# A change to a kernel

A Trainium2 kernel in raw Bass. Each change is traced through the code before it is run; then its result is given, and at the end why.

## The inputs

From the reference program:

~~~python
kernel_name = 'mk_adj_preln_d2_adj_r2_0a3ae3'
_drawn_inputs = setup_inputs
def setup_inputs(seed: int=0):
    np.random.seed(seed)
    _w = jnp.asarray
    def _rec_inputs():
        import jax
        import jax.numpy as jnp
        _gk = jax.random.key(seed)
        x = -9.806e-05 + 1 * jax.random.normal(jax.random.fold_in(_gk, 1), (4096, 64), jnp.float32)
        _a = jax.random.bernoulli(jax.random.fold_in(_gk, 2), 0.000976562, (4096, 4096))
        _a = jnp.logical_or(_a, jnp.swapaxes(_a, -1, -2))
        _a = jnp.logical_or(_a, jnp.eye(4096, dtype=bool))
        adj = _a.astype(jnp.int32)
        return (x, adj)
    x, adj = _rec_inputs()
    def _L0_gnn_setup():
        import jax, jax.numpy as jnp
        import numpy as np
        ALPHA = 0.2
        NEG_BIG = -9000000000000000.0
        key = jax.random.key(seed)
        k1, k2, k3, k4, k5 = jax.random.split(key, 5)
        N, M, F_in, F_out = (4096, 4096, 64, 64)
        item_embs = jax.random.normal(k1, (N, F_in), dtype=jnp.float32)
        entity_embs = jax.random.normal(k2, (M, F_in), dtype=jnp.float32)
        adj = jax.random.randint(k3, (N, M), 0, 2, dtype=jnp.int32)
        W = jax.random.normal(k4, (F_in, F_out), dtype=jnp.float32)
        a = jax.random.normal(k5, (2 * F_out, 1), dtype=jnp.float32)
        return {'item_embs': item_embs, 'entity_embs': entity_embs, 'adj': adj, 'W': W, 'a': a}
    _L0_gnn_all = _L0_gnn_setup()
    _L0_gnn_in = {k: v for k, v in _L0_gnn_all.items() if k in ('entity_embs', 'W', 'a')}
    del _L0_gnn_all
    def _L1_gnn_setup():
        import jax, jax.numpy as jnp
        import numpy as np
        N = 8192
        D = 64
        key = jax.random.key(seed)
        kx, ka = jax.random.split(key)
        x = jax.random.normal(kx, (N, D), dtype=jnp.float32)
        adj = jax.random.randint(ka, (N, N), 0, 2, dtype=jnp.int32)
        return {'x': x, 'adj': adj}
    _L1_gnn_all = _L1_gnn_setup()
    _L1_gnn_in = {k: v for k, v in _L1_gnn_all.items() if k in ()}
    del _L1_gnn_all
    return {'x': x, 'adj': adj, 'L0_gnn_entity_embs': _L0_gnn_in['entity_embs'], 'L0_gnn_W': _L0_gnn_in['W'], 'L0_gnn_a': _L0_gnn_in['a']}
def setup_inputs(seed=0):
    import zlib
    import numpy as np
    out = dict(_drawn_inputs(seed))
    spreads = {}
    factors = {}
    for name, (base, spread) in spreads.items():
        noise = np.random.default_rng([zlib.crc32(name.encode()), seed]).standard_normal(out[name].shape)
        drawn = base * np.exp(spread * noise) if base else spread * noise
        out[name] = jnp.asarray(drawn.astype(out[name].dtype))
    for name, factor in factors.items():
        out[name] = (out[name] * factor).astype(out[name].dtype)
    return out
~~~

## The kernel

This version passes the check below. Parts that the changes do not touch are left out, as marked.

~~~python
from contextlib import ExitStack
import concourse.bass as bass
from concourse import mybir
P = 128
F32 = mybir.dt.float32
BF16 = mybir.dt.bfloat16
# ... lines 7 to 12 stand in the diff
ALPHA = 0.2
EPS = 1e-5
HALF = 512
# ... lines 16 to 22 stand in the diff
SHIFT = 13
# ... lines 24 to 44 stand in the diff
    NP = NH // 2
    NT = M // P
    IT = N // P
    NQ = NT // 4
    first = [sum(HALVES[:b]) for b in range(NB + 1)]
    chunk0 = [f * NQ for f in first]
    NC = chunk0[NB]
    NC_STEPS = [NT * m // 2 for m in HALVES]
    start_of = [sum(NC_STEPS[:b]) for b in range(NB + 1)]
    STEPS_ALL = start_of[NB]
    def width(b):
        return HALVES[b] * HALF
# ... lines 57 to 59 left out
    def single(b):
        return HALVES[b] == 1
    def pair(b):
# ... lines 63 to 72 stand in the diff
        return max(b for b in range(NB) if chunk0[b] <= q)
    def step_of(p):
        b = block_of(p)
# ... lines 76 to 84 stand in the diff
    def read_at(b):
        return sum_at(b, NQ - 1) + 1
# ... lines 87 to 99 left out
    with ctx:
        def sb(name, shape, dt):
            return ctx.enter_context(nc.sbuf_tensor(name, shape, dt))
        def ps(name, shape, dt=F32):
# ... lines 104 to 115 stand in the diff
        enta = sb("enta", [P, NT, D + 1], F32)
        h3 = sb("h3", [P, IT, 3 * D], BF16)
        gtab = sb("gtab", [P, NT, KC], BF16)
        num = sb("num", [P, HALF], F32)
        ta = sb("ta", [P, HALF], F32)
        tm = sb("tm", [P, HALF], F32)
        rs = sb("rs", [P, HALF], F32)
        rows = sb("rows", [P, HALF], F32)
        mats = sb("mats", [P, 5, P], F32)
        eyeb = sb("eyeb", [P, P], BF16)
        onesf = sb("onesf", [P, P], F32)
# ... lines 127 to 156 stand in the diff
        pick = mats[:, 3]
        both = mats[:, 4, 0:D]
        four = mats[:, 4, D:D + 32]
        mean2 = mean.rearrange("p (s d) -> p s d", s=2)[:, :, 0]
        inv = rows[D:P]
# ... lines 162 to 196 stand in the diff
        rowp = pa[:, 3]
        def acc2(b):
            return pb[:, (2, 1)[b % 2]]
        dens = pb[:, 0]
# ... lines 201 to 203 left out
        def bank_s(i):
            return (rowp, turned)[i]
# ... lines 206 to 209 left out
        esums = pb[:, 3, 0:4 * (D + 1)]
        def bank_c(p):
            return pa[:, 1] if p == 0 else pb[:, 3]
        ld_w = sem("ld_w")
# ... lines 214 to 221 stand in the diff
        dve_chain = sem("dve_chain")
        pool_chain = sem("pool_chain")
        arep_ready = sem("arep_ready")
        wrow_ps = sem("wrow_ps")
        wrow_sb = sem("wrow_sb")
        w1_sb = sem("w1_sb")
        w8_ready = sem("w8_ready")
        m2_ready = sem("m2_ready")
        m2t_ps = sem("m2t_ps")
# ... lines 231 to 233 left out
        tb_ready = sem("tb_ready")
# ... lines 235 to 248 left out
        s8_ready = sem("s8_ready")
# ... lines 250 to 252 left out
        um_ready = sem("um_ready")
        vb_ready = sem("vb_ready")
# ... lines 255 to 261 stand in the diff
        den_sb = sem("den_sb")
        num_sb = sem("num_sb")
# ... lines 264 to 268 left out
        a_ready = sem("a_ready")
# ... lines 270 to 284 left out
        own_ready = sem("own_ready")
        piece_done = sem("piece_done")
        part_ready = sem("part_ready")
# ... lines 288 to 293 left out
        OWN = [v for v, (p, j) in enumerate(ORDER) if j // 2 == p]
        def own_at(v):
            return PIECE_AT[v] - 3
# ... lines 297 to 303 stand in the diff
            sp.dma_start(xs[:], xt).then_inc(ld_x, 16)
            for p in range(NP):
                sp.wait_ge(out_ready, p + 1)
                sp.dma_start(out[p], yp[:, p, 0:HALF]).then_inc(out_done, 16)
            sp.wait_ge(out_done, 16 * NP)
        @block.gpsimd
        def _(pool):
            g = nc.gpsimd
            steps = [0]
            def link(ins):
                steps[0] += 1
# ... lines 315 to 349 stand in the diff
            def deviations_first(p):
# ... lines 351 to 361 stand in the diff
            pool.wait_ge(esum_sb, 1)
            def third(k, dst):
                return g.tensor_tensor(dst, esp[:, 0], eyef[:, k:k + 1].to_broadcast([P, D + 1]), ALU.mult)
# ... lines 365 to 376 left out
            g.tensor_tensor(esp[:, 1], esp[:, 1], esum[:, 1], ALU.add).then_inc(esp_ready, 1)
            def deviations(b):
                pool.wait_ge(var_sb, b + 1)
                link(g.tensor_scalar(rstd[:], rstd[:], 1.0, EPS, ALU.mult, ALU.add))
                g.tensor_tensor(rstd[:], rstd[:], mhalf[:], ALU.pow).then_inc(rstd_ready, 1)
# ... lines 382 to 402 stand in the diff
                    if w < PIECES and n == own_at(w):
                        own(w)
            for w in OWN[4:6]:
                own(w)
            deviations(NP - 1)
            for w in OWN[6:]:
                own(w)
        @block.scalar
# ... lines 411 to 431 stand in the diff
            def sums_out(b):
                act.wait_ge(pv_done, start_of[b + 1])
                if single(b):
                    if b == 0:
                        act.wait_ge(esp_ready, 1)
                    sc.copy((tm, rs)[b][:], dens).then_inc(den_sb, 2)
                    sc.copy((ta, num)[b][:], acc2(b)).then_inc(num_sb, 2)
# ... lines 439 to 465 left out
            def normed_again(b):
# ... lines 467 to 469 left out
                for c in range(SUB):
                    for s in range(2):
                        k = c * 2 + s
                        e = sc.activation(hh[:, s * SUB + c], turned[:, k * D:(k + 1) * D], ACT.Copy,
                                          scale=rstd[:, k:k + 1])
                e.then_inc(hh_ready, 1)
            def highs(b):
                hh, at = natural(b)
                act.wait_ge(hh_ready, b + 1)
                sc.copy(h3[:, at, 0:D], hh).then_inc(hi_ready, 1)
            def middles(b):
                hh, at = natural(b)
                act.wait_ge(rest_ready, b + 1)
# ... lines 483 to 489 stand in the diff
                sc.activation(h0[:, p], bank_n(p), ACT.Relu).then_inc(x0_relu, 1)
# ... lines 491 to 507 left out
            sc.copy(ta[:, 0:4 * (D + 1)], esums).then_inc(esum_sb, 1)
# ... lines 509 to 523 stand in the diff
                if b >= 1 and jt == 1:
# ... lines 525 to 556 left out
        def _(dve):
            v = nc.vector
            steps = [0]
            def link(ins):
                steps[0] += 1
                ins.then_inc(dve_chain, 1)
                dve.wait_ge(dve_chain, steps[0])
            def normed(p):
                dve.wait_ge(rstd0_ps, p + 1)
                dve.wait_ge(x0_relu, p + 1)
                v.tensor_tensor(h0[:, p], h0[:, p], bank_n(p), ALU.mult).then_inc(h0_ready, 1)
            dve.wait_ge(ld_w, 32)
# ... lines 569 to 580 stand in the diff
            dve.wait_ge(lim_ps, 1)
            link(v.tensor_copy(lim[:, 0:2], turned[:, 3 * P:3 * P + 2]))
            link(v.tensor_tensor(lim[:, 2:3], lim[:, 0:1], lim[:, 1:2], ALU.add))
# ... lines 584 to 589 left out
            link(v.tensor_tensor(kq[:, 3], kq[:, 0], kq[:, 2], ALU.subtract))
            link(v.tensor_scalar(kq[:, 1], kq[:, 3], 0.5, float(STEPS), ALU.add, ALU.mult))
            link(v.tensor_scalar(kq[:, 0], kq[:, 1], ROUND, None, ALU.add))
# ... lines 593 to 608 stand in the diff
                sums = pa[:, k:k + HALVES[b]].rearrange("p k i -> p (k i)").bitcast(I32)
                dve.wait_ge(g_done, (b + 1) * NQ)
                if b >= 1:
                    dve.wait_ge(gt_ps, first[b])
                link(v.tensor_scalar(gmax[:, 0:W], sums, wk[:], None, ALU.min))
                v.scalar_tensor_tensor(out=gmax[:, 0:W], in0=sums, scalar=2.0 ** -23 / SHIFT, in1=gmax[:, 0:W],
                                       op0=ALU.mult, op1=ALU.add).then_inc(gmax_ready, 1)
            def largest(b, h):
                i = h - first[b]
                dve.wait_ge(gt_ps, h + 1)
                v.tensor_reduce(um[:, i * SUB:(i + 1) * SUB], bank_t(i).rearrange("p (c k) -> p c k", k=P),
                                X, ALU.max).then_inc(um_ready, 1)
            def shifts(b):
# ... lines 622 to 655 stand in the diff
                else:
                    dve.wait_ge(den_sb, 2 * (b + 2))
                    link(v.tensor_tensor(inv, inv, rs[D:P], ALU.add))
# ... lines 659 to 674 left out
            def normed_again(b):
# ... lines 676 to 679 left out
                v.tensor_tensor(hh.rearrange("p (s c) d -> p c s d", s=m),
                                turned.rearrange("p (c s d) -> p c s d", c=SUB, d=D)[:, :, s:s + m],
                                rstd[:].rearrange("p (c s) -> p c s", s=2)[:, :, s:s + m].unsqueeze(3).to_broadcast(
                                    [P, SUB, m, D]), ALU.mult).then_inc(hh_ready, 1)
            def rests(b):
                hh, at = natural(b)
                dve.wait_ge(hi_ready, b + 1)
                v.tensor_tensor(hh, hh, h3[:, at, 0:D], ALU.subtract).then_inc(rest_ready, 1)
            def lasts(b):
                hh, at = natural(b)
                dve.wait_ge(mid_ready, b + 1)
                v.tensor_tensor(h3[:, at, 2 * D:3 * D], hh, h3[:, at, D:2 * D], ALU.subtract).then_inc(h_ready, 1)
            def add_part(k):
# ... lines 693 to 706 stand in the diff
                W = width(b)
# ... lines 708 to 727 stand in the diff
                        inverses(b - 2)
# ... lines 729 to 742 left out
                if b + 1 < NB:
# ... lines 744 to 748 left out
                    if jt == SHIFTS[b]:
# ... lines 750 to 756 stand in the diff
            normed_again(NP - 1)
            rests(NP - 1)
            lasts(NP - 1)
            for p in range(NP):
                dve.wait_ge(piece_done, 26 + 2 * p)
                v.scalar_tensor_tensor(out=yp[:, p, 0:HALF], in0=gather(24 + 2 * p), scalar=-1.0, in1=xs[:, p],
                                       op0=ALU.add, op1=ALU.add).then_inc(out_ready, 1)
        @block.tensor
        def _(pe):
# ... lines 766 to 772 stand in the diff
                    pe.wait_ge(var0_sb, p)
                if p >= 2:
                    pe.wait_ge(vx_ready, 1)
                for c in range(SUB):
                    at = (p * SUB + c) * 2
                    mm = t.matmul(rowp[:, at:at + 2], sq0[:, p, c * P:(c + 1) * P], mean2, start=True, stop=True)
                mm.then_inc(var0_ps, 1)
            def deviation(p):
                pe.wait_ge(sd_ready, p + 1)
                pe.wait_ge(x0_relu, p + 1)
                for c in range(SUB):
                    for s in range(2):
                        k = s * SUB + c
                        mm = t.matmul(bank_n(p)[s * D:(s + 1) * D, c * P:(c + 1) * P],
# ... lines 787 to 789 left out
            def s_rows(p):
# ... lines 791 to 801 left out
                for i in range(2):
                    s = i * D
                    t.matmul(bank_s(i), w8[s:s + D], h0[s:s + D, p], start=True, stop=True).then_inc(srow_ps, 1)
            def s_cols(p):
                pe.wait_ge(h0_ready, 1 if p == 0 else NP)
                for c in range(SUB):
                    at = (p * SUB + c) * 2
                    mm = t.matmul(bank_c(p)[:, at:at + 2], h0[:, p, c * P:(c + 1) * P], w8s[:], start=True, stop=True)
                mm.then_inc(s8c_ps, 1)
# ... lines 811 to 817 stand in the diff
                    pe.wait_ge(gmax_ready, b)
# ... lines 819 to 827 stand in the diff
                i = h - first[b]
                pe.wait_ge(gmax_ready, b + 1)
                pe.wait_ge(s8_ready, 2 * (pair(b) + 1))
                if b >= 1:
                    pe.wait_ge(um_ready, first[b])
                for c in range(SUB):
                    mm = t.transpose(bank_t(i)[:, c * P:(c + 1) * P],
                                     gmax[:, i * HALF + c * P:i * HALF + (c + 1) * P], eyef)
                mm.then_inc(gt_ps, 1)
            def v_rows(b, h):
                i = h - first[b]
                pe.wait_ge(vb_ready, b + 1)
                pe.wait_ge(eyeb_ready, 1)
                pe.wait_ge(um_ready, first[b + 1])
                if b == 1:
                    pe.wait_ge(vx_ready, 1)
# ... lines 844 to 850 stand in the diff
                pe.wait_ge(esp_ready, 1)
                pe.wait_ge(lone_ready, b + 1)
                r = lone[:, cols(b)].rearrange("p (s i) -> p s i", i=HALF)
# ... lines 854 to 859 left out
            def combined():
                pe.wait_ge(den_sb, 4)
                pe.wait_ge(vx_ready, first[3])
                for s in range(2):
                    at = D + 32 * s
                    mm = t.matmul(turned[at:at + 32], four, (tm, rs)[s][:], start=True, stop=True, tile_position=(0, at))
# ... lines 866 to 882 left out
            def variance_again(b):
                pe.wait_ge(sq_ready, b + 1)
                pe.wait_ge(relu_ready, b + 1)
                for c in range(SUB):
                    mm = t.matmul(rowp[:, 2 * c:2 * c + 2], tm[:, c * P:(c + 1) * P], mean2, start=True, stop=True)
                mm.then_inc(var_ps, 1)
                for c in range(SUB):
                    mm = t.transpose(turned[:, c * P:(c + 1) * P], ta[:, c * P:(c + 1) * P], eyef)
                mm.then_inc(hn_ps, 1)
            def neighbours(v, i):
# ... lines 893 to 906 stand in the diff
                        pe.wait_ge(part_ready, VISITS.index(v - 1) + 1)
# ... lines 908 to 911 left out
                for k in range(3):
                    for s in range(2):
                        mm = t.matmul(gather(v)[s * D:(s + 1) * D, :], h3[:, jt, k * D:(k + 1) * D],
# ... lines 915 to 918 left out
                if i == SUB - 1:
                    mm.then_inc(piece_done, 1)
            def column_sums(places):
                for k in places:
                    mm = t.matmul(esums, onesf[:], enta[:, 4 * k:4 * k + 4].rearrange("p t d -> p (t d)"),
                                  start=(k == 0), stop=(k == NT // 4 - 1))
                if NT // 4 - 1 in places:
                    mm.then_inc(esum_ps, 1)
            def centred_first(p):
                if p == 3:
                    pe.wait_ge(esum_sb, 1)
                t.matmul(bank_n(p), centre, xs[:, p], start=True, stop=True).then_inc(x0_ps, 1)
            pe.wait_ge(ld_eye, 16)
            pe.wait_ge(wrow_sb, 1)
            pe.wait_ge(w1_sb, 1)
            pe.wait_ge(m2_ready, 1)
            t.transpose(turned[0:2, 2 * P:3 * P], m2[:, 0:2], eyef).then_inc(m2t_ps, 1)
            pe.wait_ge(d2_ready, 1)
            pe.wait_ge(consts, 5)
            t.matmul(turned[:, 3 * P:3 * P + 2], onesf[0:2, :], d2[:], start=True, stop=True).then_inc(lim_ps, 1)
# ... lines 939 to 967 left out
            for n in range(STEPS_ALL):
# ... lines 969 to 992 left out
                if jt == 0 and b >= 2:
# ... lines 994 to 1000 stand in the diff
                for p, f in NORM.items():
# ... lines 1002 to 1008 left out
                if jt % 2 == 1:
# ... lines 1010 to 1014 left out
                    for r in range(2):
                        for s in range(2):
                            at = r * D + s * 32
                            mm = t.matmul(dens[at:at + 32, :], onesf[:, 0:32],
# ... lines 1019 to 1033 left out
def kernel(x, adj, L0_gnn_entity_embs, L0_gnn_W, L0_gnn_a):
# ... lines 1035 to 1037 left out
    N, D = x.shape
    M = adj.shape[1]
# ... lines 1040 to 1049 stand in the diff
    wt = np.asarray(L0_gnn_W).T
    side = np.arange(P) // D
    same = (side[:, None] == side[None, :]).astype(np.float32)
# ... lines 1053 to 1075 left out
~~~

## The check

Each version is built for the chip and then run in the instruction-level simulator with its race detector on. The run must end, and the outputs must be finite and agree with the reference within bounds. A version can fail by a data race, a semaphore race, a deadlock, NaN or inf, wrong values, a read of memory that it has not written, or a refusal by the build. The simulator fills memory that was never written with NaN and refuses most reads of bytes that still belong to an earlier tile. The race detector takes semaphore waits and drains, with what follows from them, as order. Queue order serves between TensorE's matmuls and transposes, except in the row-tile case below; on another engine it does not order a compute instruction's write after an earlier compute instruction's read, whatever the distance. It also counts as data races, when nothing orders them, two engines on one PSUM bank and 32-partition quadrant, reads included; two matmuls from different row tiles of one tiling mode into one bank and quadrant; and two Pool instructions in which different Q7 cores both read or both write the same 16 partitions, the cores being counted from each operand's start partition. A wait on an engine's compute instruction covers its earlier compute instructions. Most reads of SBUF or PSUM bytes last written under another tensor's name are refused, padding included.

## Change 1, to the kernel above

~~~diff
--- before.py
+++ after.py
@@ -7,6 +7,8 @@
 FP8 = mybir.dt.float8e4
 I32 = mybir.dt.int32
 U16 = mybir.dt.uint16
+U8 = mybir.dt.uint8
+I8 = mybir.dt.int8
 ALU = mybir.AluOpType
 ACT = mybir.ActivationFunctionType
 X = mybir.AxisListType.X
@@ -16,7 +18,8 @@
 SUB = HALF // P
 HALVES = (1, 1, 2, 2, 2)
 CHUNK = 2048
-RING = 24
+UNIT = 2 * CHUNK
+SLOTS = 28
 YS = 5
 KC = 32
 STEPS = 18
@@ -24,21 +27,21 @@
 BASE = 6
 ROUND = 1.5 * 2.0 ** 23
 FLOOR = 16.0
-COLUMNS = ((0, 1, 2, 3, 4, 5, 6, 7), (0, 1, 2, 3, 4, 5, 6, 7), (2, 3, 4, 5, 6, 7, 0, 1), (4, 5, 6, 7, 0, 1, 2, 3), (6, 7, 0, 1, 2, 3, 4, 5))
+EDGE = 56
+CODE = 256 - EDGE - 48
+SPAN = 46.0
+NONE = 128.0
+STEP = 8.0
 ORDER = ((1, 0), (1, 1), (0, 0), (0, 1), (2, 0), (2, 1), (2, 2), (2, 3), (3, 0), (3, 1), (3, 2), (3, 3),
          (0, 2), (0, 3), (3, 4), (3, 5), (1, 2), (1, 3),
          (0, 4), (0, 5), (1, 4), (1, 5), (2, 4), (2, 5),
          (0, 6), (0, 7), (1, 6), (1, 7), (2, 6), (2, 7), (3, 6), (3, 7))
 PIECE_AT = (49, 53, 59, 63, 70, 74, 79, 83, 88, 92, 96, 100, 104, 108, 112, 116, 120, 124)
 PIECES = len(PIECE_AT)
-DIRECT = (0, 1, 4, 5, 6, 7, 8, 9, 10, 11, 14, 15)
-LOADED = tuple(v for v in range(len(ORDER)) if v not in DIRECT)
 VISITS = (1, 3, 7)
 OPENS = (0, 2, 4, 8, 12, 16, 22)
-PART_AT = (91, 95, 123)
-EDGES = 2
-RINGED = 4
-LOAD_AT = (28, 34, 64, 68)
+PART_AT = (75, 91, 123)
+UNDER_WAY = 11
 def graph_layers(nc, adj_t, xt, ent, w_t, a_cols, eye, out, N, M, D):
     NB = len(HALVES)
     NH = N // HALF
@@ -63,10 +66,6 @@
         return first[b] // 2
     def cols(b):
         return slice(first[b] % 2 * HALF, first[b] % 2 * HALF + width(b))
-    def tile_at(b, jt):
-        return COLUMNS[b][jt // SUB] * SUB + jt % SUB
-    def place(b, j):
-        return COLUMNS[b].index(j)
     def tiles(b):
         return 4 // HALVES[b]
     def block_of(q):
@@ -76,9 +75,29 @@
         return start_of[b] + (p - chunk0[b]) * 2
     def step_past(p):
         return step_of(p) + 2
+    def unit_at(b, u):
+        return chunk0[b] // 2 + u
+    def steps_of(U):
+        b = block_of(2 * U)
+        return start_of[b] + (2 * U - chunk0[b]) * 2
+    def chunks_of(p, j):
+        if p == 0:
+            return chunk0[0] + j, chunk0[1] + j
+        return chunk0[p + 1] + 2 * j, chunk0[p + 1] + 2 * j + 1
+    NU = NC // 2
+    def last_piece(U):
+        return max(v for v, (p, j) in enumerate(ORDER) if 2 * U in chunks_of(p, j) or 2 * U + 1 in chunks_of(p, j))
+    def free_at(U):
+        v = last_piece(U)
+        return max(steps_of(U), PIECE_AT[v] + SUB if v < PIECES else STEPS_ALL)
+    free_first = sorted(range(SLOTS), key=free_at)
+    slot_of = list(range(SLOTS)) + free_first[:NU - SLOTS]
+    def chunk_at(q):
+        return slot_of[q // 2], q % 2 * CHUNK
+    def landed_of(q):
+        return slot_of[q // 2] * 2 + q % 2, 16 * (1 + (q // 2 >= SLOTS))
     def landed_at(q):
-        n = min(24, max(0, int(q * 1.27 - 14.2))) if q < 32 else 0
-        return max(n, step_past(q - RING) + 5) if q >= RING else n
+        return min(24, max(0, int(q * 1.27 - 14.2))) if q < 32 else 2 * (q - 24) + 7
     def sum_at(b, k):
         n = landed_at(chunk0[b] + (k + 1) * HALVES[b] - 1) + (b >= 3)
         return max(n, read_at(b - 1) + 2) if b >= 2 else n
@@ -104,12 +123,11 @@
             return ctx.enter_context(nc.psum_tensor(name, shape, dt))
         def sem(name):
             return ctx.enter_context(nc.semaphore(name))
-        am = sb("am", [P, RING, CHUNK], BF16)
-        edge = sb("edge", [P, EDGES, 2 * CHUNK], FP8)
-        part = sb("part", [P, len(VISITS), HALF], F32)
+        am = sb("am", [P, SLOTS, UNIT], FP8)
+        coded = sb("coded", [P, 2, UNIT], U8)
         yp = sb("yp", [P, YS, 2 * HALF], F32)
         s8b = sb("s8b", [P, 2, 2 * HALF], F32)
-        vx = sb("vx", [P, 2, 2 * HALF], BF16)
+        vx = sb("vx", [P, 2, 2 * HALF], U8)
         gmax = sb("gmax", [P, 2 * HALF], F32)
         xs = sb("xs", [P, NP, HALF], F32)
         h0 = sb("h0", [P, NP, HALF], F32)
@@ -127,30 +145,27 @@
         w8 = sb("w8", [P, P], F32)
         w8s = sb("w8s", [P, 2], F32)
         w1c = sb("w1c", [P, 1], F32)
-        krow = sb("krow", [P, KC], F32)
         wk = sb("wk", [P, 1], F32)
-        unit = sb("unit", [P, 2 * SUB], BF16)
-        wt_sb = sb("wt_sb", [D, 2 * D], F32)
+        half = sb("half", [P, 1], F32)
+        wn = sb("wn", [P, 1], F32)
         a_sb = sb("a_sb", [D, 2], F32)
-        wrow = sb("wrow", [P, D], F32)
         tcol = sb("tcol", [P, NT], F32)
         t8neg = sb("t8neg", [P, NT], F32)
         tbias = sb("tbias", [P, NT], F32)
-        kq = sb("kq", [P, 4, NT], F32)
         pw = sb("pw", [P, NT], I32)
         m2 = sb("m2", [P, 3], F32)
         r2 = sb("r2", [2, 1], F32)
         d2 = sb("d2", [2, 2], F32)
-        lim = sb("lim", [P, 10], F32)
+        lim = sb("lim", [P, 12], F32)
+        delta = sb("delta", [P, 2], F32)
         s8c = sb("s8c", [P, IT], F32)
-        esum = sb("esum", [P, 2, D + 1], F32)
         esp = sb("esp", [P, 2, D + 1], BF16)
         mhalf = sb("mhalf", [P, 2 * SUB], F32)
         rstd0 = sb("rstd0", [P, NP, 2 * SUB], F32)
         rstd = sb("rstd", [P, 2 * SUB], F32)
         um = sb("um", [P, 2 * SUB], F32)
         vq = sb("vq", [P, 4, 2 * SUB], F32)
-        vb = sb("vb", [P, 3, 2 * SUB], BF16)
+        vb = sb("vb", [P, 2 * SUB], BF16)
         eyef = mats[:, 0]
         centre = mats[:, 1]
         mean = mats[:, 2]
@@ -162,35 +177,32 @@
         lone = rows[0:3].bitcast(BF16)
         turn32 = gmax[D:P, 0:HALF]
         cols32 = turn32.rearrange("p (c k) -> p c k", k=32)[:, :, 0:1]
-        prod = am[:, 18:22].rearrange("p c n -> p (c n)").bitcast(F32)[:, 0:NT * D].rearrange(
-            "p (t d) -> p t d", d=D)
-        arep = am[0:D, 22].bitcast(F32)[:, 0:P]
+        prod = am[:, SLOTS - 2:SLOTS].rearrange("p c n -> p (c n)").bitcast(F32).rearrange("p (t d) -> p t d", d=D)
+        wt_sb = num[0:D, 0:2 * D]
+        arep = num[0:D, 2 * D:2 * D + P]
+        kq = num[:, 256:256 + 4 * NT].rearrange("p (k t) -> p k t", t=NT)
+        wrow = num[:, 384:384 + D]
+        krow = num[:, 448:448 + KC]
+        esum = rs[:, 0:2 * (D + 1)].rearrange("p (k d) -> p k d", k=2)
+        am_flat = am[:].rearrange("p u n -> p (u n)")
         sq0 = h3[:].rearrange("p t d -> p (t d)").bitcast(F32)[:, 0:NP * HALF].rearrange("p (q i) -> p q i", i=HALF)
-        def chunks_of(p, j):
+        def masks(v, i, s):
+            p, j = ORDER[v]
             if p == 0:
-                return chunk0[0] + place(0, j), chunk0[1] + place(1, j)
-            q = chunk0[p + 1] + 2 * place(p + 1, j)
-            return q, q + 1
-        def ring_chunk(u):
-            return NC - RING + u - RINGED
-        def edges(v):
-            u = LOADED.index(v)
-            if u < RINGED:
-                flat = edge[:, u % EDGES]
+                slot, at = chunk_at(chunk0[s] + j)
+                at += i * HALF
             else:
-                flat = am[:, ring_chunk(u) % RING].bitcast(FP8)
-            if ORDER[v][0] == 0:
-                return flat.rearrange("p (s t i) -> p t s i", s=2, t=SUB)
-            return flat.rearrange("p (t s i) -> p t s i", s=2, t=SUB)
-        def edges_flat(v):
-            u = LOADED.index(v)
-            flat = edge[:, u % EDGES] if u < RINGED else am[:, ring_chunk(u) % RING].bitcast(FP8)
-            return flat.rearrange("p (c n) -> p c n", c=2)
-        def masks(v, i, s):
-            if v in DIRECT:
-                at = i % 2 * 2 * HALF + s * HALF
-                return am[:, chunks_of(*ORDER[v])[i // 2] % RING, at:at + HALF]
-            return edges(v)[:, i, s]
+                slot, at = chunk_at(chunks_of(p, j)[i // 2])
+                at += i % 2 * 2 * HALF + s * HALF
+            return am[:, slot, at:at + HALF]
+        def diagonal(v):
+            p, j = ORDER[v]
+            slot, at = chunk_at(chunk0[j % 2] + j) if p == 0 else chunk_at(chunks_of(p, j)[0])
+            step = HALF + P if p == 0 else 2 * HALF + P
+            at += slot * UNIT + (j % 2 * HALF if p else 0)
+            return am_flat[:, at:at + SUB * step].rearrange("p (i k) -> p i k", k=step)[:, :, 0:P]
+        def part(k):
+            return h0[:, (0, 1, 0)[k]]
         pa = ps("pa", [P, 4, HALF])
         pb = ps("pb", [P, 4, HALF])
         turned = pa[:, 2]
@@ -214,8 +226,7 @@
         ld_eye = sem("ld_eye")
         ld_ent = sem("ld_ent")
         ld_x = sem("ld_x")
-        landed = [sem(f"landed{k}") for k in range(RING)]
-        edges_in = {v: sem(f"edges_in{v}") for v in LOADED}
+        landed = [sem(f"landed{k}") for k in range(2 * SLOTS)]
         out_done = sem("out_done")
         consts = sem("consts")
         eyeb_ready = sem("eyeb_ready")
@@ -255,7 +266,11 @@
         vrow_ps = sem("vrow_ps")
         vx_ready = sem("vx_ready")
         lone_ready = sem("lone_ready")
-        am_ready = sem("am_ready")
+        coded_ready = sem("coded_ready")
+        wn_ps = sem("wn_ps")
+        wn_sb = sem("wn_sb")
+        wn_ready = sem("wn_ready")
+        part_added = sem("part_added")
         y_made = sem("y_made")
         exp_done = sem("exp_done")
         pv_done = sem("pv_done")
@@ -297,7 +312,7 @@
         block = ctx.enter_context(nc.Block())
         @block.sync
         def _(sp):
-            sp.dma_start(wt_sb[:], w_t).then_inc(ld_w, 16)
+            sp.dma_start(wt_sb, w_t).then_inc(ld_w, 16)
             sp.dma_start(a_sb[:], a_cols).then_inc(ld_w, 16)
             sp.dma_start(enta[:], ent).then_inc(ld_ent, 16)
             sp.dma_start(mats[:], eye).then_inc(ld_eye, 16)
@@ -315,35 +330,34 @@
                 ins.then_inc(pool_chain, 1)
                 pool.wait_ge(pool_chain, steps[0])
             def load(q):
-                if q == 18:
+                if q // 2 == SLOTS - 2:
                     pool.wait_ge(m2_ready, 1)
-                if q == 22:
-                    pool.wait_ge(wrow_ps, 1)
-                if q >= RING:
-                    pool.wait_ge(y_made, step_past(q - RING))
-                pool.dma_start(am[:, q % RING], adj_t[q]).then_inc(landed[q % RING], 16)
-            def load_edges(u):
-                v = LOADED[u]
-                if u >= RINGED:
-                    pool.wait_ge(y_made, step_past(ring_chunk(u)))
-                elif u >= EDGES:
-                    pool.wait_ge(piece_done, LOADED[u - EDGES] + 1)
-                q, r = chunks_of(*ORDER[v])
-                pool.dma_start(edges_flat(v), adj_t[q:r + 1:r - q].rearrange("c p n -> p c n")).then_inc(edges_in[v], 16)
-            g.iota(krow[:], [[1, KC]], base=0, channel_multiplier=0,
+                if q >= UNDER_WAY:
+                    k, n = landed_of(q - UNDER_WAY)
+                    pool.wait_ge(landed[k], n)
+                if q // 2 >= SLOTS:
+                    U = slot_of[q // 2]
+                    pool.wait_ge(coded_ready, U + 1)
+                    pool.wait_ge(piece_done, last_piece(U) + 1)
+                slot, at = chunk_at(q)
+                pool.dma_start(am[:, slot, at:at + CHUNK], adj_t[q]).then_inc(landed[landed_of(q)[0]], 16)
+            g.iota(krow, [[1, KC]], base=0, channel_multiplier=0,
                    allow_small_or_imprecise_dtypes=True).then_inc(consts, 1)
             for k in range(P // KC):
                 link(g.iota(wk[k * KC:(k + 1) * KC], [[0, 1]], base=1, channel_multiplier=1,
                             allow_small_or_imprecise_dtypes=True))
             g.tensor_scalar(wk[:], wk[:], float(STEPS), 0.0, ALU.mult, ALU.add).then_inc(consts, 1)
             g.memset(onesf[:], 1.0).then_inc(consts, 1)
-            g.memset(unit[:], 1.0).then_inc(consts, 1)
+            g.memset(half[:], 0.5).then_inc(consts, 1)
             g.memset(mhalf[:], -0.5).then_inc(consts, 1)
             pool.wait_ge(consts, 5)
             for q in range(4):
                 load(q)
             pool.wait_ge(w1_sb, 1)
             g.tensor_tensor(w8[:], onesf[:], w1c[:].to_broadcast([P, P]), ALU.mult).then_inc(w8_ready, 1)
+            pool.wait_ge(wn_sb, 1)
+            link(g.tensor_tensor(wn[:], wn[:], half[:], ALU.pow))
+            g.tensor_scalar(wn[:], wn[:], 1.001 * D ** 0.5, 0.0, ALU.mult, ALU.add).then_inc(wn_ready, 1)
             pool.wait_ge(ld_eye, 16)
             link(g.tensor_tensor(w8s[:], w1c[:].to_broadcast([P, 2]), mean2, ALU.mult))
             g.tensor_scalar(w8s[:], w8s[:], float(D), 0.0, ALU.mult, ALU.add).then_inc(w8_ready, 1)
@@ -351,11 +365,11 @@
                 pool.wait_ge(var0_sb, p + 1)
                 link(g.tensor_scalar(rstd0[:, p], rstd0[:, p], 1.0, EPS, ALU.mult, ALU.add))
                 g.tensor_tensor(rstd0[:, p], rstd0[:, p], mhalf[:], ALU.pow).then_inc(sd_ready, 1)
-            for q in range(4, 18):
+            for q in range(4, UNDER_WAY):
                 load(q)
             deviations_first(0)
             deviations_first(1)
-            for q in range(18, RING):
+            for q in range(UNDER_WAY, 24):
                 load(q)
             deviations_first(2)
             deviations_first(3)
@@ -382,21 +396,20 @@
             def own(w):
                 p, j = ORDER[w]
                 pool.wait_ge(eyeb_ready, 1)
-                pool.wait_ge(edges_in[w], 16)
-                for i in range(SUB):
-                    e = edges(w)[:, i, j % 2, i * P:(i + 1) * P]
-                    g.tensor_tensor(e, e, eyeb[:], ALU.add, saturate=False).then_inc(own_ready, 1)
-            def edges_at(u):
-                return step_past(ring_chunk(u)) if u >= RINGED else LOAD_AT[u]
-            q, u = RING, 0
+                pool.wait_ge(coded_ready, chunks_of(p, j)[j % 2 if p == 0 else 0] // 2 + 1)
+                e = diagonal(w)
+                g.tensor_tensor(e, e, eyeb[:].unsqueeze(1).to_broadcast([P, SUB, P]), ALU.add,
+                                saturate=False).then_inc(own_ready, 1)
+            def load_step(q):
+                if q // 2 < SLOTS:
+                    return max(0, int((q - 24) * 1.4))
+                return free_at(slot_of[q // 2])
+            q = 24
             for n in range(STEPS_ALL):
                 b, jt = block_at(n)
-                while q < NC and step_past(q - RING) <= n:
+                while q < NC and load_step(q) <= n:
                     load(q)
                     q += 1
-                while u < len(LOADED) and edges_at(u) <= n:
-                    load_edges(u)
-                    u += 1
                 if b >= 2 and jt == FIN[b - 2]["vs"] + 1:
                     deviations(b - 2)
                 for w in OWN:
@@ -411,21 +424,26 @@
         def _(act):
             sc = nc.scalar
             act.wait_ge(wrow_ps, 1)
-            sc.copy(wrow[:], turned[:, 0:D]).then_inc(wrow_sb, 1)
+            sc.copy(wrow, turned[:, 0:D]).then_inc(wrow_sb, 1)
             sc.activation(w1c[:], turned[:, D:D + 1], ACT.Copy, scale=1 - ALPHA).then_inc(w1_sb, 1)
+            act.wait_ge(wn_ps, 1)
+            sc.copy(wn[:], turned[:, D:D + 1]).then_inc(wn_sb, 1)
             act.wait_ge(ld_eye, 16)
             sc.copy(eyeb[:], eyef).then_inc(eyeb_ready, 1)
             def s_rows(p):
+                if p == 0:
+                    act.wait_ge(tb_ready, 1)
                 if p >= 2:
                     act.wait_ge(y_made, start_of[p])
                 for i in range(2):
                     act.wait_ge(srow_ps, 2 * p + i + 1)
-                    sc.copy(s8b[:, p % 2, i * HALF:(i + 1) * HALF], bank_s(i)).then_inc(s8_ready, 1)
+                    sc.activation(s8b[:, p % 2, i * HALF:(i + 1) * HALF], bank_s(i), ACT.Copy,
+                                  scale=delta[:, 1:2]).then_inc(s8_ready, 1)
             def v_rows(b, h):
                 i = h - first[b]
                 act.wait_ge(vrow_ps, h + 1)
                 if b >= 3 and i == 0:
-                    act.wait_ge(am_ready, chunk0[b - 1])
+                    act.wait_ge(coded_ready, chunk0[b - 1] // 2)
                     act.wait_ge(lone_ready, b - 1)
                 at = h % 2 * HALF
                 sc.copy(vx[:, pair(b) % 2, at:at + HALF], bank_s(i)).then_inc(vx_ready, 1)
@@ -483,7 +501,10 @@
                 sc.copy(h3[:, at, D:2 * D], hh).then_inc(mid_ready, 1)
             def move_out(k):
                 act.wait_ge(piece_done, VISITS[k] + 1)
-                sc.copy(part[:, k], pb[:, 3]).then_inc(part_ready, 1)
+                act.wait_ge(a_ready, (1, 2, 2)[k])
+                if k == 2:
+                    act.wait_ge(part_added, 1)
+                sc.copy(part(k), pb[:, 3]).then_inc(part_ready, 1)
             def squares_first(p):
                 act.wait_ge(x0_ps, p + 1)
                 sc.activation(sq0[:, p], bank_n(p), ACT.Square).then_inc(x0_sq, 1)
@@ -509,15 +530,14 @@
             for p in range(2, NP):
                 squares_first(p)
                 variances_first(p)
-            act.wait_ge(tb_ready, 1)
             for n in range(STEPS_ALL):
                 b, jt = block_at(n)
                 act.wait_ge(y_made, n + 1)
                 m = 2 // HALVES[b]
                 for r in range(m):
                     y = yp[:, n % YS, r * HALF:r * HALF + width(b)]
-                    at = tile_at(b, jt * m + r)
-                    e = sc.activation(y, y, ACT.Exp, bias=tbias[:, at:at + 1])
+                    at = jt * m + r
+                    e = sc.activation(y, y, ACT.Exp, bias=tbias[:, at:at + 1], scale=delta[:, 0:1])
                 e.then_inc(exp_done, 1)
                 if n == COLS_AT[-1] + 1:
                     s_cols(range(1, NP))
@@ -569,12 +589,11 @@
             v.tensor_copy(arep, a_sb[:, 1:2].to_broadcast([D, P])).then_inc(arep_ready, 1)
             dve.wait_ge(wrow_sb, 1)
             dve.wait_ge(ld_ent, 16)
-            link(v.tensor_tensor(prod, enta[:, :, 0:D], wrow[:].unsqueeze(1).to_broadcast([P, NT, D]), ALU.mult))
+            link(v.tensor_tensor(prod, enta[:, :, 0:D], wrow.unsqueeze(1).to_broadcast([P, NT, D]), ALU.mult))
             link(v.tensor_reduce(tcol[:], prod, X, ALU.add))
             v.tensor_reduce(m2[:, 0:1], tcol[:], X, ALU.max)
             link(v.tensor_reduce(m2[:, 2:3], tcol[:], X, ALU.min))
             v.tensor_scalar(m2[:, 1:2], m2[:, 2:3], -1.0, None, ALU.mult).then_inc(m2_ready, 1)
-            v.tensor_scalar(t8neg[:], tcol[:], ALPHA - 1.0, None, ALU.mult)
             dve.wait_ge(m2t_ps, 1)
             link(v.tensor_reduce(r2[:], turned[0:2, 2 * P:3 * P], X, ALU.max))
             v.tensor_scalar(d2[:], eyef[0:2, 0:2], r2[:], None, ALU.mult).then_inc(d2_ready, 1)
@@ -593,16 +612,27 @@
             link(v.tensor_scalar(kq[:, 1], kq[:, 0], ROUND, None, ALU.subtract))
             v.tensor_scalar(pw[:], kq[:, 1], SHIFT * 2.0 ** 23, BASE * 2.0 ** 23, ALU.mult, ALU.add)
             dve.wait_ge(consts, 5)
-            link(v.tensor_tensor(gtab[:], krow[:].unsqueeze(1).to_broadcast([P, NT, KC]),
+            link(v.tensor_tensor(gtab[:], krow.unsqueeze(1).to_broadcast([P, NT, KC]),
                                  kq[:, 2].unsqueeze(2).to_broadcast([P, NT, KC]), ALU.is_equal))
             v.tensor_tensor(gtab[:], gtab[:], pw[:].bitcast(F32).unsqueeze(2).to_broadcast([P, NT, KC]),
                             ALU.mult).then_inc(gtab_ready, 1)
             link(v.tensor_scalar(lim[:, 5:6], lim[:, 2:3], 1.0 / ((KC - 1.0) * STEPS), None, ALU.mult))
             link(v.tensor_scalar(lim[:, 6:7], lim[:, 5:6], -1.5 * STEPS + 0.5 - BASE / SHIFT + 0.05, None, ALU.mult))
             link(v.tensor_tensor(lim[:, 7:8], lim[:, 6:7], lim[:, 1:2], ALU.subtract))
-            link(v.tensor_scalar(lim[:, 8:9], lim[:, 7:8], -ALPHA, 0.0, ALU.mult, ALU.max))
-            link(v.tensor_scalar(lim[:, 9:10], lim[:, 8:9], FLOOR, None, ALU.add))
-            v.tensor_scalar(tbias[:], tcol[:], lim[:, 9:10], None, ALU.add).then_inc(tb_ready, 1)
+            link(v.tensor_scalar(lim[:, 8:9], lim[:, 0:1], ALPHA, lim[:, 0:1], ALU.mult, ALU.max))
+            dve.wait_ge(wn_ready, 1)
+            link(v.tensor_tensor(lim[:, 9:10], lim[:, 8:9], wn[:], ALU.add))
+            link(v.tensor_scalar(lim[:, 10:11], lim[:, 7:8], -ALPHA, lim[:, 9:10], ALU.mult, ALU.add))
+            link(v.tensor_scalar(lim[:, 10:11], lim[:, 10:11], 1.0 / SPAN, STEP, ALU.mult, ALU.max))
+            link(v.tensor_scalar(delta[:, 0:1].bitcast(I32), lim[:, 10:11].bitcast(I32), 0x7F800000, None,
+                                 ALU.bitwise_and))
+            link(v.tensor_scalar(delta[:, 0:1], delta[:, 0:1], 2.0, None, ALU.mult))
+            link(v.reciprocal(delta[:, 1:2], delta[:, 0:1]))
+            link(v.tensor_scalar(lim[:, 10:11], delta[:, 0:1], 48.0, lim[:, 9:10], ALU.mult, ALU.subtract))
+            link(v.tensor_scalar(lim[:, 11:12], lim[:, 9:10], delta[:, 1:2], CODE - NONE, ALU.mult, ALU.add))
+            link(v.tensor_scalar(lim[:, 8:9], delta[:, 1:2], -1.0, None, ALU.mult))
+            v.tensor_scalar(t8neg[:], tcol[:], ALPHA - 1.0, delta[:, 1:2], ALU.mult, ALU.mult)
+            v.tensor_scalar(tbias[:], tcol[:], lim[:, 10:11], None, ALU.add).then_inc(tb_ready, 1)
             def read_sums(b):
                 W = width(b)
                 k = first[b] % 2
@@ -622,34 +652,31 @@
                 s = HALVES[b] * SUB
                 dve.wait_ge(um_ready, first[b + 1])
                 dve.wait_ge(s_col, 1 if pair(b) == 0 else 2)
-                v.tensor_scalar(vq[:, 3, 0:s], um[:, 0:s], STEPS / 2.0, -3e38, ALU.is_ge, ALU.mult)
                 link(v.tensor_scalar(vq[:, 0, 0:s], um[:, 0:s], lim[:, 5:6], lim[:, 7:8], ALU.mult, ALU.add))
                 link(v.tensor_tensor(vq[:, 1, 0:s], vq[:, 0, 0:s], s8c[:, first[b] * SUB:first[b + 1] * SUB], ALU.add))
                 link(v.scalar_tensor_tensor(out=vq[:, 2, 0:s], in0=vq[:, 0, 0:s], scalar=ALPHA, in1=vq[:, 1, 0:s],
                                             op0=ALU.mult, op1=ALU.max))
-                link(v.tensor_scalar(vb[:, 0, 0:s], vq[:, 2, 0:s], -1.0, lim[:, 9:10], ALU.mult, ALU.subtract))
-                link(v.scalar_tensor_tensor(out=vb[:, 1, 0:s], in0=vq[:, 3, 0:s], scalar=-8.0, in1=vb[:, 0, 0:s],
-                                            op0=ALU.add, op1=ALU.max))
+                link(v.tensor_scalar(vq[:, 1, 0:s], vq[:, 2, 0:s], lim[:, 8:9], lim[:, 11:12], ALU.mult, ALU.add))
+                link(v.scalar_tensor_tensor(out=vq[:, 0, 0:s], in0=um[:, 0:s], scalar=STEPS / 2.0, in1=vq[:, 1, 0:s],
+                                            op0=ALU.is_ge, op1=ALU.mult))
                 if b >= 1:
                     dve.wait_ge(vrow_ps, first[b])
-                v.tensor_tensor(vb[:, 2, 0:s].bitcast(U16), vb[:, 1, 0:s].bitcast(U16),
-                                unit[:, 0:s].bitcast(U16), ALU.bitwise_xor).then_inc(vb_ready, 1)
-            def put_shift(b, c):
-                q = chunk0[b] + c
-                if c == 0:
+                v.tensor_scalar(vb[:, 0:s], vq[:, 0, 0:s], NONE, None, ALU.add).then_inc(vb_ready, 1)
+            def put_codes(b, u):
+                U = unit_at(b, u)
+                if u == 0:
                     dve.wait_ge(vx_ready, first[b + 1])
-                for w in DIRECT:
-                    if q in chunks_of(*ORDER[w]):
-                        dve.wait_ge(piece_done, w + 1)
-                at = am[:, q % RING:q % RING + 2].bitcast(U16).rearrange("p c (t i) -> p (c t) i", t=tiles(b))
-                v.tensor_tensor(at, at, vx[:, pair(b) % 2, cols(b)].bitcast(U16).unsqueeze(1).to_broadcast(
-                    [P, 2 * tiles(b), width(b)]), ALU.bitwise_xor).then_inc(am_ready, 2)
+                t = 2 * tiles(b)
+                v.tensor_tensor(coded[:, U % 2].bitcast(U16).rearrange("p (t i) -> p t i", t=t),
+                                am[:, slot_of[U]].bitcast(U16).rearrange("p (t i) -> p t i", t=t),
+                                vx[:, pair(b) % 2, cols(b)].bitcast(U16).unsqueeze(1).to_broadcast(
+                                    [P, t, width(b) // 2]), ALU.add).then_inc(coded_ready, 1)
             def lone_rows(b):
                 dve.wait_ge(vx_ready, first[b + 1])
                 if b >= 2:
                     dve.wait_ge(pv_done, start_of[b - 1] + LONE_AT + 2)
-                v.tensor_scalar(lone[:, cols(b)], vx[0:3, pair(b) % 2, cols(b)], -2.0 ** 126 * (1 - 2.0 ** -9), None,
-                                ALU.is_le).then_inc(lone_ready, 1)
+                v.tensor_scalar(lone[:, cols(b)], vx[0:3, pair(b) % 2, cols(b)], NONE, None,
+                                ALU.is_equal).then_inc(lone_ready, 1)
             def inverses(b):
                 if b == 0:
                     dve.wait_ge(inv_in, 1)
@@ -693,14 +720,14 @@
                 p = ORDER[VISITS[k]][0]
                 dve.wait_ge(part_ready, k + 1)
                 dve.wait_ge(xc_ps, unit_of(2 * p + 1))
-                return v.tensor_tensor(xs[:, p], xs[:, p], part[:, k], ALU.add)
+                v.tensor_tensor(xs[:, p], xs[:, p], part(k), ALU.add).then_inc(part_added, 1)
             normed(0)
             normed(1)
             dve.wait_ge(eyeb_ready, 1)
             read_sums(0)
             largest(0, 0)
             shifts(0)
-            put_shift(0, 0)
+            put_codes(0, 0)
             lone_rows(0)
             for n in range(STEPS_ALL):
                 b, jt = block_at(n)
@@ -708,20 +735,20 @@
                 c = jt // 2
                 if jt == 0:
                     dve.wait_ge(s8_ready, 2 * (pair(b) + 1))
-                if jt % 2 == 0:
-                    dve.wait_ge(am_ready, chunk0[b] + c + 1)
+                if jt % SUB == 0:
+                    dve.wait_ge(coded_ready, unit_at(b, c // 2) + 1)
                 if n >= YS:
                     dve.wait_ge(pv_done, n - YS + 1)
                 m = 2 // HALVES[b]
                 for r in range(m):
-                    at = tile_at(b, jt * m + r)
-                    e = jt % 2 * 2 * HALF + r * HALF
+                    at = jt * m + r
+                    e = jt % SUB * 2 * HALF + r * HALF
                     y = v.scalar_tensor_tensor(out=yp[:, n % YS, r * HALF:r * HALF + W], in0=s8b[:, pair(b) % 2, cols(b)],
-                                               scalar=t8neg[:, at:at + 1], in1=am[:, (chunk0[b] + c) % RING, e:e + W],
+                                               scalar=t8neg[:, at:at + 1], in1=coded[:, unit_at(b, c // 2) % 2, e:e + W].bitcast(I8),
                                                op0=ALU.max, op1=ALU.add)
                 y.then_inc(y_made, 1)
                 if jt % SUB == SUB - 1 and c + 1 < HALVES[b] * NQ:
-                    put_shift(b, c + 1)
+                    put_codes(b, c // 2 + 1)
                 if b >= 2:
                     f = FIN[b - 2]
                     if jt == f["inv"]:
@@ -750,7 +777,7 @@
                         shifts(b + 1)
                     if n + 1 == start_of[b + 1]:
                         lone_rows(b + 1)
-                        put_shift(b + 1, 0)
+                        put_codes(b + 1, 0)
             inverses(NP - 1)
             weighted(NP - 1)
             rows_on(NP - 1)
@@ -766,7 +793,9 @@
             t = nc.tensor
             pe.wait_ge(arep_ready, 1)
             t.matmul(turned[:, 0:D], arep, wt_sb[:, 0:D], start=True, stop=True)
-            t.matmul(turned[:, D:D + 1], wt_sb[:], a_sb[:, 0:1], start=True, stop=True).then_inc(wrow_ps, 1)
+            t.matmul(turned[:, D:D + 1], wt_sb, a_sb[:, 0:1], start=True, stop=True).then_inc(wrow_ps, 1)
+            pe.wait_ge(w8_ready, 1)
+            t.matmul(turned[:, D:D + 1], w8[0:D], w1c[0:D], start=True, stop=True).then_inc(wn_ps, 1)
             def variance(p):
                 pe.wait_ge(x0_sq, p + 1)
                 if p >= 1:
@@ -811,7 +840,7 @@
             def biggest(b, k):
                 m, T, W = HALVES[b], tiles(b), width(b)
                 for q in range(chunk0[b] + k * m, chunk0[b] + (k + 1) * m):
-                    pe.wait_ge(landed[q % RING], 16 * (q // RING + 1))
+                    pe.wait_ge(landed[landed_of(q)[0]], landed_of(q)[1])
                 if b == 1 and k == 0:
                     pe.wait_ge(s_col, 1)
                 if b >= 2 and k == 0:
@@ -819,9 +848,10 @@
                 for i in range(m):
                     for g in range(4):
                         jt = 4 * k + g
-                        at = jt % T * W + i * HALF
-                        mm = t.matmul(pa[g * KC:(g + 1) * KC, first[b] % 2 + i], gtab[:, tile_at(b, jt)],
-                                      am[:, (chunk0[b] + jt // T) % RING, at:at + HALF],
+                        slot, at = chunk_at(chunk0[b] + jt // T)
+                        at += jt % T * W + i * HALF
+                        mm = t.matmul(pa[g * KC:(g + 1) * KC, first[b] % 2 + i], gtab[:, jt],
+                                      am[:, slot, at:at + HALF],
                                       start=(k == 0), stop=(k == NQ - 1), tile_position=(0, g * KC))
                 mm.then_inc(g_done, 1)
             def turn(b, h):
@@ -844,7 +874,7 @@
                     pe.wait_ge(var0_sb, NP)
                 for c in range(SUB):
                     k = i * SUB + c
-                    mm = t.matmul(bank_s(i)[:, c * P:(c + 1) * P], vb[:, 2, k:k + 1].to_broadcast([P, P]), eyeb[:],
+                    mm = t.matmul(bank_s(i)[:, c * P:(c + 1) * P], vb[:, k:k + 1].to_broadcast([P, P]), eyeb[:],
                                   start=True, stop=True)
                 mm.then_inc(vrow_ps, 1)
             def lone_rows(b):
@@ -893,14 +923,11 @@
                 p, j = ORDER[v]
                 jt = j * SUB + i
                 if i == 0:
-                    if v in DIRECT:
-                        for q in chunks_of(p, j):
-                            pe.wait_ge(landed[q % RING], 16 * (q // RING + 1))
-                    else:
-                        pe.wait_ge(edges_in[v], 16)
+                    for q in chunks_of(p, j):
+                        pe.wait_ge(landed[landed_of(q)[0]], landed_of(q)[1])
                     pe.wait_ge(h_ready, unit_of(j))
                     if v in OWN:
-                        pe.wait_ge(own_ready, (OWN.index(v) + 1) * SUB)
+                        pe.wait_ge(own_ready, OWN.index(v) + 1)
                     if v == 0:
                         pe.wait_ge(s_col, 2)
                     elif v - 1 in VISITS:
@@ -994,7 +1021,7 @@
                     pe.wait_ge(num_sb, 2 * (b - 1))
                 final = n + 1 == start_of[b + 1]
                 for s in range(2):
-                    at = tile_at(b, 2 * jt + s if single(b) else jt)
+                    at = 2 * jt + s if single(b) else jt
                     t.matmul(acc2(b)[s * D:(s + 1) * D, :], enta[:, at, 0:D],
                              yp[:, n % YS, s * HALF:(s + 1) * HALF],
                              start=(jt == 0), stop=final, tile_position=(0, s * D))
@@ -1040,10 +1067,9 @@
     NT, NP = M // P, N // HALF // 2
     parts = []
     r = 0
-    for m, order in zip(HALVES, COLUMNS):
+    for m in HALVES:
         t = 4 // m
-        a = np.asarray(adj)[r:r + m * HALF].reshape(m * HALF, M // HALF, HALF)[:, list(order)]
-        a = a.reshape(m * HALF, NT // t, t, P).transpose(1, 3, 2, 0)
+        a = np.asarray(adj)[r:r + m * HALF].reshape(m * HALF, NT // t, t, P).transpose(1, 3, 2, 0)
         parts.append(a.reshape(NT // t, P, CHUNK))
         r += m * HALF
     e = np.ascontiguousarray(np.asarray(L0_gnn_entity_embs).reshape(NT, P, D).transpose(1, 0, 2))
~~~

### Trace

1. The hunks in order.
- Constants: U8 and I8, UNIT 4096, SLOTS 28, EDGE/CODE/SPAN/NONE/STEP. COLUMNS, DIRECT and LOADED go; UNDER_WAY 11.
- Index helpers: units of two chunks, `slot_of`, `landed_of`, `free_at`.
- SBUF: `am` becomes FP8 `[P, 28, 4096]`; `coded` and `half`/`wn`/`delta` are new; `edge` and `part` go; `vx` becomes U8.
- Views: `prod` in slots 26 and 27; `wt_sb`, `arep`, `kq`, `wrow`, `krow` in `num`; `esum` in `rs`; `part` in `h0`.
- Semaphores: 56 `landed`, `coded_ready`, `wn_ps`, `wn_sb`, `wn_ready`, `part_added`.
- Pool: loads, the `wn` square root, one add per own piece.
- ACT: a copy of `wn` out of `turned`, scaled `s8b`, scaled exponent.
- DVE: `lim`/`delta` chain, integer codes, `put_codes`.
- PE: one new matmul into `turned[:, D:D+1]`, new wait values, plain tile indices.

2. Does the kernel still fit? In bytes per partition: am 114688, coded 8192, enta 8320, h3 12288, gtab 2048, five rows 10240, mats 2560, eyeb and onesf 768, yp 20480, s8b 8192, vx 2048, gmax 4096, xs and h0 16384. That is 210304. w8 is 512 and the small tensors come to 1380, for 212196 in all. Rounding the small ones up to 32 bytes adds about 320, giving about 212500. The Trainium skill's SBUF page puts the usable space near 208 KiB, which is 212992. It fits by a few hundred bytes.

3. Unit geometry. chunk0 = 0, 8, 16, 32, 48, 64, so NC = 64 and NU = 32. Units 0 to 27 take their own slots and four later units reuse early ones. In `put_codes` at b = 0, tiles is 4, t is 8, and 2048 U16 words give 256 per row; `width(b) // 2` is 256. At b = 2, t is 4 with 512 per row, and 1024 // 2 is 512. Shapes agree.

4. The code arithmetic. An fp8 1.0 is 0x38 = 56 = EDGE. `lim[:, 11:12]` is bound/delta + 24, so v is 152 + (bound − shift)/delta, and SPAN keeps the quotient at or below 46. Thus v is at most 198, v + 56 is at most 254, and no carry crosses bytes. U16 sums stay below 65536, exact in the Vector engine's fp32. In `vb`, bf16 values from 128 to 256 round to integers. Read as I8, an edge is −48 + (bound − shift)/delta. Times delta, plus `tbias` = tcol + 48 delta − bound, that leaves tcol − shift. A non-edge lies 56 delta lower, and at most about 46 delta can be regained. The values close. Whether the builder encodes the `0x7F800000` immediate as raw bits is not visible in the code; the skill's scalar-operand page takes an immediate as raw bits in that mode.

5. The new start-up chain, as written. PE: `t.matmul(turned[:, D:D + 1], wt_sb, a_sb[:, 0:1], ...).then_inc(wrow_ps, 1)`, then `pe.wait_ge(w8_ready, 1)`, then `t.matmul(turned[:, D:D + 1], w8[0:D], w1c[0:D], ...).then_inc(wn_ps, 1)`. ACT: wait wrow_ps, copy `wrow`, write `w1c` (w1_sb), wait wn_ps, `sc.copy(wn[:], turned[:, D:D + 1]).then_inc(wn_sb, 1)`. Pool: after w1_sb it writes `w8` (w8_ready 1), waits wn_sb, and makes `wn` (wn_ready).

6. Does the new matmul overwrite `turned` while ACT still reads it? Its wait on w8_ready 1 follows from w1_sb, the later of ACT's two reads. `w8` and `w1c` are both written by then. This side closes on `pool.wait_ge(w1_sb, 1)`.

7. Is there a cycle? DVE waits for wn_ready before `lim[:, 9:10]`. Pool needs wn_sb, ACT needs wn_ps, PE needs w8_ready, Pool needs w1_sb, ACT needs wrow_ps. None of these needs tb_ready. ACT's `s_rows(0)` now waits for tb_ready, but its srow_ps comes from `h0`, which `normed(0)` makes after tb_ready on DVE anyway. No cycle among the printed lines.

8. What orders the next PE write to `turned` after ACT's `wn` read? After the helper definitions PE runs `pe.wait_ge(ld_eye, 16)`, `pe.wait_ge(wrow_sb, 1)`, `pe.wait_ge(w1_sb, 1)`, `pe.wait_ge(m2_ready, 1)`, then `t.transpose(turned[0:2, 2 * P:3 * P], m2[:, 0:2], eyef)`. The bank is `pa[:, 2]` and the quadrant is partitions 0 to 31. ACT's copy reads column 64 of that bank on all 128 partitions, so both touch bank and quadrant 0.

9. Each wait is tested for a path from wn_sb.
- ld_eye is a DMA from the sync queue, with no wait before it in the printed lines.
- wrow_sb and w1_sb are incremented by ACT instructions before the `wn` copy, so they say nothing of it.
- m2_ready comes from DVE, whose waits up to there are ld_w 32, wrow_sb 1, ld_ent 16 and its own chain. The first DVE wait that follows from wn_sb is `dve.wait_ge(wn_ready, 1)`, in the `lim[:, 9:10]` chain, after m2_ready, d2_ready and lim_ps have all been used.

No path exists. The run of lines from `column_sums` through the transpose and the `lim_ps` matmul is printed whole, so no wait hides there.

10. The following matmul, `turned[:, 3 * P:3 * P + 2]`, waits for d2_ready and consts 5. Pool raises the five consts before it waits for wn_sb, and d2_ready comes from m2t_ps. So that write also lacks an order after the `wn` read. DVE's `tensor_reduce` on `turned[0:2, 2 * P:3 * P]` likewise shares the bank with ACT's read, with nothing between. The PSUM page of the skill calls any two engines on one bank and quadrant a collision, at disjoint columns too.

11. Could simulated timing save it? ACT's copy probably finishes during the long `prod` multiply on DVE, but the detector takes only semaphores and drains as order. Elapsed time closes nothing.

12. The rest, briefly. `diagonal(v)` reaches its blocks by stride 640 when p is 0 and 1152 otherwise, matching `masks`. Reused slots wait for coded_ready and piece_done in `load`. `prod` in slots 26 and 27 is guarded by `q // 2 == SLOTS - 2` waiting for m2_ready. Lines of the sums and `a_ready` users are left out, so the `rs` and `h0` reuses cannot be closed fully.

13. Weighing. Values, space and slot reuse hold as far as printed. The first fault is the unordered pair on bank `pa[:, 2]`: ACT's `sc.copy(wn[:], turned[:, D:D + 1])` against PE's transpose into `turned[0:2, 2 * P:3 * P]`. It is present on every schedule, since no wait on wn_sb or anything after it precedes the transpose. The forecast is a data race in PSUM.

Verdict before the run: it fails with a data race (chance of passing: 6 in 100).

### Result

The version failed with a data race.

~~~text
PsumBankConflict: PSUM bank conflict (core 0): PE WRITE(pa) and the earlier Activation READ(pa) both use PSUM bank 2, partitions 0-31, and nothing orders them: the earlier instruction is Activation instruction #3 and engine PE is only synchronized with Activation instructions through #2.
Prior Instruction I-313 : ACT TensorCopy wait:S[wn_ps]>=1 out=[dt.float32@wn_set:[[1, 128], [1, 1]]] in=[dt.float32@pa_set+1088:[[2048, 128], [1, 1]]]  update:S[wn_sb]++1
Current Instruction I-1481 :  PE Matmult wait:S[m2_ready]>=1 out=[dt.float32@pa_set+1280:[[2048, 2], [1, 128]]] in=[dt.float32@mats_set:[[640, 128], [1, 128]], dt.float32@m2_set:[[3, 128], [1, 2]]] start_tensor_calc=True stop_tensor_calc=True is_transpose=True tile_size=(128, 32) tile_position=(0, 0)  update:S[m2t_ps]++1
~~~

## Trying a fix

Steps 8 and 9 found it: ACT instruction #3 reads pa bank 2 at byte 1088, column 64, and PE's transpose writes byte 1280 after `wait:S[m2_ready]>=1`. PE knows ACT only through #2, the `w1_sb` copy. A wait on `wn_sb` before the transpose must supply the order; it also covers step 10's pairs.

~~~diff
--- before.py
+++ after.py
@@ -959,4 +959,5 @@
             pe.wait_ge(wrow_sb, 1)
             pe.wait_ge(w1_sb, 1)
+            pe.wait_ge(wn_sb, 1)
             pe.wait_ge(m2_ready, 1)
             t.transpose(turned[0:2, 2 * P:3 * P], m2[:, 0:2], eyef).then_inc(m2t_ps, 1)
~~~

The wait puts ACT's read of `turned[:, D:D + 1]` before the transpose, and through `m2t_ps` before DVE's reduce and the `lim_ps` matmul. It cannot deadlock: PE has already issued the `wn_ps` matmul, and ACT needs nothing later. No space or count changes. The early stop may have hidden a fault in the reuse of `h0` or `rs`, in the integer immediate, or in rounding; these keep the risk substantial. Chance of passing: 77 in 100.

The patched version passed the check.

The pass confirms that no race, deadlock or build refusal remains in the simulator; the patched version was not run on a chip. The wait cures the fault and gives up only the overlap of the transpose with the `wn` copy. "at byte 1088" and "byte 1280" are wrong: these offsets count fp32 elements, since the partition step of 2048 is `pa`'s row of 4·512 elements. No further place needs mending.

## Why change 1 failed

The rule, on the skill's PSUM page, goes by bank and 32-partition quadrant, whatever the columns. Before the change `w1_sb` marked the last printed ACT read ahead of the transpose, which protected it.

On a chip an overlap raises `PSUM_COLLISION` with wrong data likely, by the PSUM page. Nothing excludes it, though start-up timing may usually separate the two; not run.

The trace in hindsight. Steps 8 and 9 decided it: the shared bank, then each of the four waits tested for a path from `wn_sb`. The recount agrees with steps 2 and 4: 212196 bytes before rounding, `CODE - NONE` = 24, top code 198 and sum 254.

The pass of the patched version settles, for the simulator and its inputs, the doubts left open: the space total, the raw `0x7F800000` immediate in step 4, and the reuse of `rs` and `h0` in step 12, which rested on left-out lines. The further unordered pairs of step 10 are gone there too: the `lim_ps` matmul follows the new wait on PE, and DVE's `tensor_reduce` follows it through `m2t_ps`.

To carry over. When a change adds an engine's read of a PSUM bank that TensorE writes again, check that TensorE's next write in that bank and quadrant comes after a wait on the new read's own semaphore or on one that follows from it, not only on those of the earlier reads, even where the columns are disjoint.
